# A change to a kernel

A Trainium2 kernel in raw Bass. Each change is traced through the code before it is run; then its result is given, and at the end why.

## The inputs

From the reference program:

~~~python
kernel_name = 'mk_rec_standalone_d1_rec_r8_7afc72'
~~~

The reference program's inputs, by name, type and shape:

~~~text
r_item_seq: int32 [512, 200]
L0_rec_emb: float32 [12500, 128]
L0_rec_W: float32 [128, 384]
L0_rec_U: float32 [128, 384]
L0_rec_b_i: float32 [384]
L0_rec_b_r: float32 [384]
L0_rec_Wout: float32 [128, 100]
L0_rec_bout: float32 [100]
~~~

## The kernel

This version passes the check below.

~~~python
from contextlib import ExitStack
import concourse.bass as bass
from concourse import mybir
F32 = mybir.dt.float32
BF16 = mybir.dt.bfloat16
I32 = mybir.dt.int32
ALU = mybir.AluOpType
ACT = mybir.ActivationFunctionType
AX = mybir.AxisListType
P = 128
BLOCKS = 4
CHAINS = ((0, 1), (2, 3))
WIDTH = 2 * P
RAW = 12
RING = 16
SLOW_STEP = 11
SLOW_BLOCK = 3
BATCH_ROWS = 32
CHUNK = 8
HALF = CHUNK // 2
GROUP = 4
STAGES = 6
AHEAD = 4
PINNED = 1.0e30
def gru(nc: bass.Bass, item_seq, emb_cols, W, U, b_i, b_r, Wout, bout, out):
    BATCH, STEPS = item_seq.shape
    D, ITEMS = emb_cols.shape
    GATES = W.shape[1]
    CLASSES = Wout.shape[1]
    assert D == P and GATES == 3 * D and BATCH == BLOCKS * P and 1 <= RAW <= RING
    TURNS = (STEPS - RAW) // RING
    LEFT = STEPS - RAW - TURNS * RING
    assert SLOW_STEP < min(RAW, LEFT)
    BOTH = range(len(CHAINS))
    TILES = ITEMS // P
    REST = ITEMS - TILES * P
    CHUNKS = TILES // CHUNK
    GROUPS = TILES // GROUP
    PIECES = TILES + 2
    assert TILES == CHUNKS * CHUNK + 1 and TILES == GROUPS * GROUP + 1 and 0 < REST < P
    assert ITEMS <= RING * BLOCKS * GATES
    rows = nc.dram_tensor("rows", [ITEMS + 1 + P, D], F32, kind="Internal").ap()
    row_tiles = rows[0:TILES * P, :].rearrange("(p j) n -> p j n", j=TILES)
    table = nc.dram_tensor("table", [ITEMS + 1 + P, GATES], F32, kind="Internal").ap()
    slow_rows = nc.dram_tensor("slow_rows", [TURNS + 1, P], I32, kind="Internal").ap()
    table_tiles = table[0:TILES * P, :].rearrange("(p j) n -> p j n", j=TILES)
    with ExitStack() as ctx:
        def sb(name, shape, dt=F32):
            return ctx.enter_context(nc.sbuf_tensor(name, shape, dt))
        def sem(name):
            return ctx.enter_context(nc.semaphore(name))
        def per_chain(name):
            return [sem(f"{name}{c}") for c in BOTH]
        def chain_tiles(name):
            return [sb(f"{name}{c}", [P, WIDTH]) for c in BOTH]
        arena = sb("arena", [P, RING * BLOCKS * GATES])
        raw = sb("raw", [P, RAW * BLOCKS * D])
        turned = [sb(f"turned{q}", [P, CHUNK, D]) for q in range(STAGES)]
        turned_last = sb("turned_last", [P, 3, D])
        proj = [sb(f"proj{q}", [P, GROUP, GATES]) for q in range(AHEAD)]
        def ring_row(s, k, g):
            first = (s * BLOCKS + k) * GATES + g * D
            return arena[:, first:first + D]
        def ring_rows(s, k):
            first = (s * BLOCKS + k) * GATES
            return arena[:, first:first + GATES]
        def raw_row(t, k):
            first = (t * BLOCKS + k) * D
            return raw[:, first:first + D]
        SEQS = BLOCKS * STEPS
        assert 4 * SEQS <= RAW * BLOCKS * D
        def scratch(i):
            return raw[:, i * SEQS:(i + 1) * SEQS].rearrange("p (k t) -> p k t", k=BLOCKS)
        item_f, row_f, pad_f, over_f = (scratch(i) for i in range(4))
        seq = sb("seq", [P, BLOCKS, STEPS], I32)
        row_table = sb("row_table", [P, STEPS, BLOCKS], I32)
        slow_numbers = sb("slow_numbers", [1, (TURNS + 1) * P], I32)
        copy_i = sb("copy_i", [P, 1], I32)
        copy_f = sb("copy_f", [P, 1])
        masked = sb("masked", [P, RAW * BLOCKS], BF16)
        pins = sb("pins", [P, P], BF16)
        pad_row = sb("pad_row", [1, GATES])
        pad_raw = sb("pad_raw", [1, D])
        ident = sb("ident", [P, P])
        W_sb = sb("W_sb", [P, GATES])
        U_sb = sb("U_sb", [P, GATES])
        Wout_sb = sb("Wout_sb", [P, CLASSES])
        bout_sb = sb("bout_sb", [P, CLASSES])
        bi = sb("bi", [P, 3])
        br = sb("br", [P, 3])
        b_gates = sb("b_gates", [P, 2])
        xT = chain_tiles("xT")
        h = chain_tiles("h")
        r = chain_tiles("r")
        rh = chain_tiles("rh")
        pre = chain_tiles("pre")
        cand = chain_tiles("cand")
        zh = chain_tiles("zh")
        logits = sb("logits", [P, BLOCKS, CLASSES])
        exps = sb("exps", [P, BLOCKS, CLASSES])
        top = sb("top", [P, BLOCKS])
        total = sb("total", [P, BLOCKS])
        inv_total = sb("inv_total", [P, BLOCKS])
        bank = [ctx.enter_context(nc.psum_tensor(f"bank{i}", [P, 512], F32)) for i in range(8)]
        reset_sum = [bank[4 * c][:, 0:WIDTH] for c in BOTH]
        update_sum = [bank[4 * c + 1][:, 0:WIDTH] for c in BOTH]
        cand_h = [bank[4 * c + 2][:, 0:WIDTH] for c in BOTH]
        cand_x = [bank[4 * c + 2][:, WIDTH:2 * WIDTH] for c in BOTH]
        x_sum = [bank[4 * c + 3][:, 0:WIDTH] for c in BOTH]
        logit_bank = bank[3]
        turn_bank = bank[0:4]
        proj_bank = bank[4:8]
        s_seq = sem("seq_loaded")
        s_w = sem("W_loaded")
        s_params = sem("parameters_loaded")
        s_const = sem("constants_ready")
        s_ident0 = sem("ident_zeroed")
        s_ident = sem("ident_ready")
        s_pins = sem("pins_ready")
        s_idx = sem("index_steps")
        s_copy = sem("copy_row_steps")
        s_setup = sem("setup_steps")
        s_bias = sem("biases_ready")
        s_emb = [sem(f"emb_loaded{q}") for q in range(CHUNKS + 1)]
        s_turned = sem("emb_turned")
        s_tact = sem("turned_copied_scalar")
        s_tdve = sem("turned_copied_vector")
        s_rows = [sem(f"rows_stored{q}") for q in range(STAGES)]
        s_rows_last = sem("last_rows_stored")
        s_proj = sem("projected")
        s_pact = sem("proj_copied_scalar")
        s_pdve = sem("proj_copied_vector")
        s_store = [sem(f"table_stored{q}") for q in range(AHEAD)]
        s_padrow = sem("pad_rows_stored")
        s_slot = [[sem(f"slot{s}_block{k}_gathered") for k in range(BLOCKS)] for s in range(RING)]
        s_slow_rows = sem("slow_rows_stored")
        s_slow_numbers = sem("slow_rows_on_one_partition")
        s_slow = sem("slow_rows_fetched")
        s_x = per_chain("x_turned")
        s_xT = per_chain("xT_ready")
        s_free = per_chain("rows_transposed")
        s_reset = per_chain("reset_summed")
        s_update = per_chain("update_summed")
        s_cand = per_chain("cand_summed")
        s_r = per_chain("r_ready")
        s_z = per_chain("z_ready")
        s_rh = per_chain("rh_ready")
        s_pre = per_chain("pre_ready")
        s_tanh = per_chain("cand_ready")
        s_zh = per_chain("zh_ready")
        s_zc = per_chain("zc_ready")
        s_h = per_chain("h_ready")
        s_logit_ps = sem("logits_summed")
        s_soft = sem("softmax_steps")
        s_exp = sem("exp_ready")
        s_prob = sem("probs_ready")
        s_out = sem("out_stored")
        block = ctx.enter_context(nc.Block())
        def over_table_steps(eng, one_turn):
            with eng.Fori(0, TURNS) as turn:
                one_turn(turn, RING)
            one_turn(TURNS, LEFT)
        def table_stores(q):
            return len(range(q, GROUPS, AHEAD)) + (3 if q == GROUPS % AHEAD else 0)
        def columns(i):
            return arena[:, i * P:min((i + 1) * P, ITEMS)]
        @block.sync
        def _(sp):
            for q in range(CHUNKS):
                sp.dma_start(arena[:, q * CHUNK * P:(q + 1) * CHUNK * P],
                             emb_cols[:, q * CHUNK * P:(q + 1) * CHUNK * P]).then_inc(s_emb[q], 16)
            sp.dma_start(arena[:, CHUNKS * CHUNK * P:ITEMS], emb_cols[:, CHUNKS * CHUNK * P:ITEMS]
                         ).then_inc(s_emb[CHUNKS], 16)
            for q in range(CHUNKS):
                sp.wait_ge(s_tact, q + 1)
                sp.wait_ge(s_tdve, q + 1)
                sp.dma_start(row_tiles[:, q * CHUNK:(q + 1) * CHUNK, :], turned[q % STAGES][:, :, :]
                             ).then_inc(s_rows[q % STAGES], 16)
            sp.wait_ge(s_tact, CHUNKS + 2)
            sp.wait_ge(s_tdve, CHUNKS + 1)
            sp.dma_start(row_tiles[:, TILES - 1, :], turned_last[:, 0, :]).then_inc(s_rows_last, 16)
            sp.dma_start(rows[TILES * P:ITEMS, :], turned_last[0:REST, 1, :]).then_inc(s_rows_last, 16)
            sp.dma_start(rows[ITEMS + 1:ITEMS + 1 + P, :], turned_last[:, 2, :]).then_inc(s_rows_last, 16)
            for g in range(GROUPS):
                sp.wait_ge(s_pact, (g + 1) * (GROUP // 2))
                sp.wait_ge(s_pdve, (g + 1) * (GROUP // 2))
                sp.dma_start(table_tiles[:, g * GROUP:(g + 1) * GROUP, :], proj[g % AHEAD][:, :, :]
                             ).then_inc(s_store[g % AHEAD], 16)
            last = proj[GROUPS % AHEAD]
            s_last = s_store[GROUPS % AHEAD]
            sp.wait_ge(s_pact, GROUPS * (GROUP // 2) + 1)
            sp.dma_start(table_tiles[:, TILES - 1, :], last[:, 0, :]).then_inc(s_last, 16)
            sp.wait_ge(s_pdve, GROUPS * (GROUP // 2) + 1)
            sp.dma_start(table[TILES * P:ITEMS, :], last[0:REST, 1, :]).then_inc(s_last, 16)
            sp.wait_ge(s_pact, GROUPS * (GROUP // 2) + 2)
            sp.dma_start(table[ITEMS + 1:ITEMS + 1 + P, :], last[:, 2, :]).then_inc(s_last, 16)
            with nc.allow_non_contiguous_dma("a column of row numbers for each turn, written once"):
                sp.wait_ge(s_idx, 8)
                sp.dma_start(slow_rows.rearrange("n p -> p n"),
                             row_table[:, RAW + SLOW_STEP:STEPS:RING, SLOW_BLOCK]).then_inc(s_slow_rows, 16)
            sp.wait_ge(s_slow_rows, 16)
            sp.dma_start(slow_numbers[:, :], slow_rows.rearrange("n p -> (n p)").unsqueeze(0)
                         ).then_inc(s_slow_numbers, 16)
            for q in range(AHEAD):
                sp.wait_ge(s_store[q], 16 * table_stores(q))
            sp.wait_ge(s_padrow, 16 * 2)
            sp.wait_ge(s_slow_numbers, 16)
            row = [ctx.enter_context(sp.register(f"row{i}")) for i in range(BATCH_ROWS)]
            def slow_block(turn):
                for first in range(0, P, BATCH_ROWS):
                    sp.load(row, slow_numbers[0:1, bass.ds(turn * P + first, BATCH_ROWS)])
                    if first == 0:
                        if isinstance(turn, int):
                            sp.wait_ge(s_slot[SLOW_STEP][SLOW_BLOCK], 16)
                        else:
                            sp.wait_ge(s_free[1], (turn - 1) * RING + SLOW_STEP + 1)
                    for i in range(BATCH_ROWS):
                        p = first + i
                        sp.dma_start(ring_rows(SLOW_STEP, SLOW_BLOCK)[p:p + 1, :],
                                     table[bass.ds(sp.snap(row[i], min_val=0, max_val=ITEMS + P), 1), :]
                                     ).then_inc(s_slow, 16)
            slow_block(0)
            with sp.Fori(1, TURNS + 1) as turn:
                slow_block(turn)
            sp.wait_ge(s_prob, 1)
            sp.dma_start(out.rearrange("(k p) n -> p k n", p=P), exps[:, :, :]).then_inc(s_out, 16)
            sp.wait_ge(s_out, 16)
        @block.gpsimd
        def _(pool):
            pool.memset(ident[:, :], 0.0).then_inc(s_ident0, 1)
            pool.memset(pins[:, :], 0.0).then_inc(s_ident0, 1)
            pool.wait_ge(s_ident0, 1)
            pool.affine_select(out=ident[:, :], in_=ident[:, :], compare_op=ALU.not_equal, fill=1.0,
                               base=0, pattern=[[-1, P]], channel_multiplier=1).then_inc(s_ident, 1)
            pool.wait_ge(s_ident0, 2)
            pool.affine_select(out=pins[:, :], in_=pins[:, :], compare_op=ALU.not_equal, fill=PINNED,
                               base=0, pattern=[[-1, P]], channel_multiplier=1).then_inc(s_pins, 1)
            pool.iota(copy_i[:, :], pattern=[[1, 1]], base=2, channel_multiplier=1).then_inc(s_copy, 1)
            pool.wait_ge(s_copy, 1)
            pool.tensor_copy(copy_f[:, :], copy_i[:, :]).then_inc(s_copy, 1)
            pool.wait_ge(s_seq, 16)
            pool.tensor_copy(item_f, seq[:, :, :]).then_inc(s_idx, 1)
            pool.wait_ge(s_idx, 1)
            pool.wait_ge(s_copy, 2)
            pool.tensor_scalar(over_f, item_f, float(ITEMS), copy_f[:, 0:1], ALU.is_ge, ALU.mult
                               ).then_inc(s_copy, 1)
            pool.tensor_scalar(row_f, item_f, 0.0, float(ITEMS), ALU.is_lt, ALU.mult).then_inc(s_idx, 1)
            pool.wait_ge(s_idx, 2)
            pool.tensor_tensor(row_f, row_f, item_f, ALU.add).then_inc(s_idx, 1)
            pool.tensor_scalar(pad_f, item_f, 0.0, float(ITEMS), ALU.is_equal, ALU.mult).then_inc(s_idx, 1)
            pool.tensor_scalar(masked[:, :].rearrange("p (t k) -> p t k", k=BLOCKS),
                               item_f[:, :, 0:RAW].rearrange("p k t -> p t k"), 0.0, None, ALU.is_equal
                               ).then_inc(s_pins, 1)
            pool.wait_ge(s_idx, 4)
            pool.tensor_scalar(row_f, row_f, 0.0, float(ITEMS - 1), ALU.max, ALU.min).then_inc(s_idx, 1)
            pool.wait_ge(s_idx, 5)
            pool.tensor_tensor(row_f, row_f, pad_f, ALU.add).then_inc(s_idx, 1)
            pool.wait_ge(s_idx, 6)
            pool.wait_ge(s_copy, 3)
            pool.tensor_tensor(row_f, row_f, over_f, ALU.add).then_inc(s_idx, 1)
            pool.wait_ge(s_idx, 7)
            pool.tensor_copy(row_table[:, :, :], row_f.rearrange("p k t -> p t k")).then_inc(s_idx, 1)
            pool.wait_ge(s_idx, 8)
            pool.wait_ge(s_pins, 2)
            pool.wait_ge(s_padrow, 16 * 2)
            for q in range(STAGES):
                pool.wait_ge(s_rows[q], 16 * len(range(q, CHUNKS, STAGES)))
            pool.wait_ge(s_rows_last, 16 * 3)
            for t in range(RAW):
                for k in range(BLOCKS):
                    pool.indirect_dma_start(
                        raw_row(t, k), None, rows,
                        bass.IndirectOffsetOnAxis(row_table[:, t, k:k + 1], 0)
                    ).then_inc(s_slot[t][k], 16)
            for q in range(AHEAD):
                pool.wait_ge(s_store[q], 16 * table_stores(q))
            for t in range(RAW, STEPS):
                n = t - RAW
                s = n % RING
                for c in BOTH:
                    if n >= RING:
                        pool.wait_ge(s_free[c], n - RING + 1)
                    for k in CHAINS[c]:
                        if (s, k) == (SLOW_STEP, SLOW_BLOCK):
                            continue
                        if n < RAW:
                            pool.wait_ge(s_slot[n][k], 16)
                        pool.indirect_dma_start(
                            ring_rows(s, k), None, table,
                            bass.IndirectOffsetOnAxis(row_table[:, t, k:k + 1], 0)
                        ).then_inc(s_slot[s][k], 16)
        @block.tensor
        def _(pe):
            def project(i):
                if i >= AHEAD:
                    pe.wait_ge((s_pact, s_pdve)[i % 2], (i - AHEAD) // 2 + 1)
                if i < TILES + 1:
                    n = min(P, ITEMS - i * P)
                    cols = columns(i)
                else:
                    n = P
                    cols = arena[:, ITEMS - 1:ITEMS].to_broadcast([P, P])
                pe.matmul(proj_bank[i % AHEAD][0:n, 0:GATES], cols, W_sb[:, :],
                          start=True, stop=True).then_inc(s_proj, 1)
            def turn_tile(b, j, first, n, opens=True):
                cols = arena[:, first:first + n] if n else arena[:, ITEMS - 1:ITEMS].to_broadcast([P, P])
                return pe.matmul(turn_bank[b][0:n or P, j * P:(j + 1) * P], cols, ident[:, :],
                                 start=opens, stop=True, is_transpose=True, skip_group_check=True)
            pe.wait_ge(s_ident, 1)
            pe.wait_ge(s_w, 16)
            for q in range(CHUNKS):
                for half in range(2):
                    if q >= 2:
                        pe.wait_ge((s_tact, s_tdve)[half], q - 1)
                    if half == 0:
                        pe.wait_ge(s_emb[q], 16)
                    for j in range(HALF):
                        last = turn_tile(2 * (q % 2) + half, j, (q * CHUNK + half * HALF + j) * P, P, j == 0)
                    last.then_inc(s_turned, 1)
                project(q)
            pe.wait_ge(s_emb[CHUNKS], 16)
            pe.wait_ge(s_tact, CHUNKS)
            pe.wait_ge(s_tdve, CHUNKS)
            turn_tile(0, 0, (TILES - 1) * P, P).then_inc(s_turned, 1)
            turn_tile(1, 0, TILES * P, REST).then_inc(s_turned, 1)
            turn_tile(2, 0, 0, 0).then_inc(s_turned, 1)
            for i in range(CHUNKS, PIECES):
                project(i)
            def turn_rows(t, c):
                for i, k in enumerate(CHAINS[c]):
                    pe.wait_ge(s_slot[t][k], 16)
                    last = pe.matmul(x_sum[c][:, i * P:(i + 1) * P], raw_row(t, k), ident[:, :],
                                     start=(i == 0), stop=True, is_transpose=True, skip_group_check=True)
                last.then_inc(s_x[c], 1)
            def x_gates(t, c):
                pe.wait_ge(s_xT[c], t + 1)
                pe.matmul(reset_sum[c], W_sb[:, D:2 * D], xT[c][:, :], start=True, stop=False, skip_group_check=True)
                pe.matmul(cand_x[c], W_sb[:, 2 * D:3 * D], xT[c][:, :], start=True, stop=False, skip_group_check=True)
            def x_update(t, c):
                pe.matmul(update_sum[c], W_sb[:, 0:D], xT[c][:, :], start=True, stop=False, skip_group_check=True)
                for i, k in enumerate(CHAINS[c]):
                    n = t * BLOCKS + k
                    pe.matmul(update_sum[c][:, i * P:(i + 1) * P], masked[:, n:n + 1].to_broadcast([P, P]),
                              pins[:, :], start=False, stop=False, skip_group_check=True)
            def transpose_rows(turn, s, c):
                for i, k in enumerate(CHAINS[c]):
                    for n, (dst, g) in enumerate(((reset_sum[c], 1), (cand_x[c], 2))):
                        if n == 0 and (s, k) == (SLOW_STEP, SLOW_BLOCK):
                            pe.wait_ge(s_slow, (turn + 1) * (P * 16))
                        elif n == 0:
                            pe.wait_ge(s_slot[s][k], turn * 16 + (32 if s < RAW else 16))
                        pe.matmul(dst[:, i * P:(i + 1) * P], ring_row(s, k, g), ident[:, :],
                                  start=(i == 0), stop=False, is_transpose=True, skip_group_check=True)
            def transpose_update(s, c):
                for i, k in enumerate(CHAINS[c]):
                    last = pe.matmul(update_sum[c][:, i * P:(i + 1) * P], ring_row(s, k, 0), ident[:, :],
                                     start=(i == 0), stop=False, is_transpose=True, skip_group_check=True)
                last.then_inc(s_free[c], 1)
            def h_gates(t, c):
                pe.wait_ge(s_h[c], t + 1)
                pe.matmul(reset_sum[c], U_sb[:, D:2 * D], h[c][:, :], start=False, stop=True,
                          skip_group_check=True).then_inc(s_reset[c], 1)
                pe.matmul(cand_h[c], U_sb[:, 2 * D:3 * D], h[c][:, :], start=False, stop=True,
                          skip_group_check=True).then_inc(s_cand[c], 1)
            def h_update(c):
                pe.matmul(update_sum[c], U_sb[:, 0:D], h[c][:, :], start=False, stop=True,
                          skip_group_check=True).then_inc(s_update[c], 1)
            pe.wait_ge(s_pact, (PIECES + 1) // 2)
            pe.wait_ge(s_pdve, PIECES // 2)
            pe.wait_ge(s_tact, CHUNKS + 2)
            pe.wait_ge(s_tdve, CHUNKS + 1)
            pe.wait_ge(s_pins, 2)
            pe.wait_ge(s_params, 16 * 5)
            for t in range(RAW):
                turn_rows(t, 0)
                if t > 0:
                    h_gates(t - 1, 1)
                    x_update(t - 1, 1)
                    pe.wait_ge(s_pre[0], t)
                    h_update(1)
                x_gates(t, 0)
                turn_rows(t, 1)
                h_gates(t, 0)
                x_update(t, 0)
                if t > 0:
                    pe.wait_ge(s_pre[1], t)
                h_update(0)
                x_gates(t, 1)
            h_gates(RAW - 1, 1)
            x_update(RAW - 1, 1)
            pe.wait_ge(s_pre[0], RAW)
            h_update(1)
            def one_turn(turn, steps):
                for s in range(steps):
                    t = RAW + turn * RING + s
                    transpose_rows(turn, s, 0)
                    h_gates(t, 0)
                    transpose_update(s, 0)
                    pe.wait_ge(s_pre[1], t)
                    h_update(0)
                    transpose_rows(turn, s, 1)
                    h_gates(t, 1)
                    transpose_update(s, 1)
                    pe.wait_ge(s_pre[0], t + 1)
                    h_update(1)
            over_table_steps(pe, one_turn)
            for c in BOTH:
                pe.wait_ge(s_h[c], STEPS + 1)
                for i, k in enumerate(CHAINS[c]):
                    last = pe.matmul(logit_bank[:, k * CLASSES:(k + 1) * CLASSES],
                                     h[c][:, i * P:(i + 1) * P], Wout_sb[:, :], start=(k == 0),
                                     stop=True, skip_group_check=True)
            last.then_inc(s_logit_ps, 1)
        @block.scalar
        def _(act):
            act.dma_start(W_sb[:, :], W).then_inc(s_w, 16)
            act.dma_start(seq[:, :, :], item_seq.rearrange("(k p) t -> p k t", p=P)).then_inc(s_seq, 16)
            for dst, src in ((U_sb, U), (bi, b_i), (br, b_r), (Wout_sb, Wout), (bout_sb, bout.partition_broadcast(P))):
                act.dma_start(dst[:, :], src).then_inc(s_params, 16)
            act.wait_ge(s_const, 2)
            act.dma_start(rows[ITEMS:ITEMS + 1, :], pad_raw[:, :]).then_inc(s_padrow, 16)
            act.dma_start(table[ITEMS:ITEMS + 1, :], pad_row[:, :]).then_inc(s_padrow, 16)
            def copy_proj(i):
                g = i // GROUP
                act.wait_ge(s_proj, i + 1)
                if g >= AHEAD:
                    act.wait_ge(s_store[g % AHEAD], g // AHEAD * 16)
                act.copy(proj[g % AHEAD][:, i % GROUP, :], proj_bank[i % AHEAD][:, 0:GATES]).then_inc(s_pact, 1)
            for q in range(CHUNKS):
                act.wait_ge(s_turned, 2 * q + 1)
                if q >= STAGES:
                    act.wait_ge(s_rows[q % STAGES], q // STAGES * 16)
                act.copy(turned[q % STAGES][:, 0:HALF, :].rearrange("p j n -> p (j n)"),
                         turn_bank[2 * (q % 2)][:, :]).then_inc(s_tact, 1)
                if q % 2 == 0:
                    copy_proj(q)
            act.wait_ge(s_turned, 2 * CHUNKS + 1)
            act.copy(turned_last[:, 0, :], turn_bank[0][:, 0:D]).then_inc(s_tact, 1)
            act.wait_ge(s_turned, 2 * CHUNKS + 3)
            act.copy(turned_last[:, 2, :], turn_bank[2][:, 0:D]).then_inc(s_tact, 1)
            for i in range(CHUNKS, PIECES, 2):
                copy_proj(i)
            act.wait_ge(s_bias, 1)
            def turned_x(t, c):
                act.wait_ge(s_x[c], t + 1)
                act.copy(xT[c][:, :], x_sum[c]).then_inc(s_xT[c], 1)
            def gates(t, c):
                act.wait_ge(s_reset[c], t + 1)
                act.activation(r[c][:, :], reset_sum[c], ACT.Sigmoid, bias=b_gates[:, 1:2]).then_inc(s_r[c], 1)
                act.wait_ge(s_update[c], t + 1)
                act.activation(update_sum[c], update_sum[c], ACT.Sigmoid, bias=b_gates[:, 0:1]).then_inc(s_z[c], 1)
                act.wait_ge(s_pre[c], t + 1)
                act.activation(cand[c][:, :], pre[c][:, :], ACT.Tanh, bias=bi[:, 2:3]).then_inc(s_tanh[c], 1)
            for t in range(RAW):
                turned_x(t, 0)
                if t > 0:
                    gates(t - 1, 1)
                turned_x(t, 1)
                gates(t, 0)
            gates(RAW - 1, 1)
            def one_turn(turn, steps):
                for s in range(steps):
                    t = RAW + turn * RING + s
                    for c in BOTH:
                        gates(t, c)
            over_table_steps(act, one_turn)
            act.wait_ge(s_soft, 3)
            act.activation(exps[:, :, :], logits[:, :, :], ACT.Exp).then_inc(s_exp, 1)
        @block.vector
        def _(dve):
            dve.memset(pad_raw[:, :], 0.0).then_inc(s_const, 1)
            dve.memset(pad_row[:, :], 0.0).then_inc(s_setup, 1)
            for c in BOTH:
                dve.memset(h[c][:, :], 0.0).then_inc(s_h[c], 1)
            dve.wait_ge(s_setup, 1)
            dve.memset(pad_row[:, 0:D], PINNED).then_inc(s_const, 1)
            def copy_proj(i, n=P):
                g = i // GROUP
                dve.wait_ge(s_proj, i + 1)
                if g >= AHEAD:
                    dve.wait_ge(s_store[g % AHEAD], g // AHEAD * 16)
                dve.tensor_copy(proj[g % AHEAD][0:n, i % GROUP, :], proj_bank[i % AHEAD][0:n, 0:GATES]
                                ).then_inc(s_pdve, 1)
            for q in range(CHUNKS):
                dve.wait_ge(s_turned, 2 * q + 2)
                if q >= STAGES:
                    dve.wait_ge(s_rows[q % STAGES], q // STAGES * 16)
                dve.tensor_copy(turned[q % STAGES][:, HALF:CHUNK, :].rearrange("p j n -> p (j n)"),
                                turn_bank[2 * (q % 2) + 1][:, :]).then_inc(s_tdve, 1)
                if q % 2 == 1:
                    copy_proj(q)
            dve.wait_ge(s_turned, 2 * CHUNKS + 2)
            dve.tensor_copy(turned_last[0:REST, 1, :], turn_bank[1][0:REST, 0:D]).then_inc(s_tdve, 1)
            for i in range(CHUNKS + 1, PIECES, 2):
                copy_proj(i, min(P, ITEMS - i * P))
            dve.wait_ge(s_params, 16 * 5)
            dve.tensor_tensor(b_gates[:, :], bi[:, 0:2], br[:, 0:2], ALU.add).then_inc(s_bias, 1)
            def reset_h(t, c):
                dve.wait_ge(s_cand[c], t + 1)
                dve.wait_ge(s_r[c], t + 1)
                dve.scalar_tensor_tensor(out=rh[c][:, :], in0=cand_h[c], scalar=br[:, 2:3], in1=r[c][:, :],
                                         op0=ALU.add, op1=ALU.mult).then_inc(s_rh[c], 1)
            def new_h(t, c):
                dve.wait_ge(s_zc[c], t + 1)
                dve.tensor_tensor(h[c][:, :], zh[c][:, :], update_sum[c], ALU.subtract).then_inc(s_h[c], 1)
            def rest(t, c):
                dve.wait_ge(s_rh[c], t + 1)
                dve.tensor_tensor(pre[c][:, :], rh[c][:, :], cand_x[c], ALU.add).then_inc(s_pre[c], 1)
                dve.wait_ge(s_z[c], t + 1)
                dve.tensor_tensor(zh[c][:, :], update_sum[c], h[c][:, :], ALU.mult).then_inc(s_zh[c], 1)
                dve.wait_ge(s_zh[c], t + 1)
                dve.wait_ge(s_tanh[c], t + 1)
                dve.scalar_tensor_tensor(out=update_sum[c], in0=update_sum[c], scalar=1.0, in1=cand[c][:, :],
                                         op0=ALU.subtract, op1=ALU.mult).then_inc(s_zc[c], 1)
            def one_step(t):
                reset_h(t, 0)
                if not isinstance(t, int) or t > 0:
                    new_h(t - 1, 1)
                rest(t, 0)
                reset_h(t, 1)
                new_h(t, 0)
                rest(t, 1)
            for t in range(RAW):
                one_step(t)
            def one_turn(turn, steps):
                for s in range(steps):
                    one_step(RAW + turn * RING + s)
            over_table_steps(dve, one_turn)
            new_h(STEPS - 1, 1)
            dve.wait_ge(s_logit_ps, 1)
            dve.tensor_tensor(logits[:, :, :],
                              logit_bank[:, 0:BLOCKS * CLASSES].rearrange("p (k n) -> p k n", k=BLOCKS),
                              bout_sb[:, :].unsqueeze(1).to_broadcast([P, BLOCKS, CLASSES]), ALU.add
                              ).then_inc(s_soft, 1)
            dve.wait_ge(s_soft, 1)
            dve.tensor_reduce(top[:, :], logits[:, :, :], AX.X, ALU.max).then_inc(s_soft, 1)
            dve.wait_ge(s_soft, 2)
            dve.tensor_tensor(logits[:, :, :], logits[:, :, :],
                              top[:, :].unsqueeze(2).to_broadcast([P, BLOCKS, CLASSES]), ALU.subtract
                              ).then_inc(s_soft, 1)
            dve.wait_ge(s_exp, 1)
            dve.tensor_reduce(total[:, :], exps[:, :, :], AX.X, ALU.add).then_inc(s_soft, 1)
            dve.wait_ge(s_soft, 4)
            dve.reciprocal(inv_total[:, :], total[:, :]).then_inc(s_soft, 1)
            dve.wait_ge(s_soft, 5)
            dve.tensor_tensor(exps[:, :, :], exps[:, :, :],
                              inv_total[:, :].unsqueeze(2).to_broadcast([P, BLOCKS, CLASSES]), ALU.mult
                              ).then_inc(s_prob, 1)
_INS = ["r_item_seq", "L0_rec_emb", "L0_rec_W", "L0_rec_U", "L0_rec_b_i", "L0_rec_b_r", "L0_rec_Wout", "L0_rec_bout"]
def kernel(**inputs):
    import numpy as np
    import concourse.bacc as bacc
    from concourse.bass_utils import run_bass_kernel_spmd as run
    nc = bacc.Bacc("TRN2", target_bir_lowering=False, num_devices=1)
    arrays, args = {}, []
    for name in _INS:
        a = np.asarray(inputs[name])
        if name == "L0_rec_emb":
            whole = a.shape[0] // P * P
            tiles = a[:whole].reshape(P, whole // P, -1).transpose(2, 1, 0)
            a = np.concatenate([tiles.reshape(a.shape[1], whole), a[whole:].T], axis=1)
        if name in ("L0_rec_b_i", "L0_rec_b_r"):
            a = a.reshape(3, -1).T
        a = np.ascontiguousarray(a)
        arrays[f"in_{name}"] = a
        args.append(nc.dram_tensor(f"in_{name}", a.shape, mybir.dt.from_np(a.dtype), kind="ExternalInput").ap())
    shape = (inputs["r_item_seq"].shape[0], inputs["L0_rec_Wout"].shape[1])
    out = nc.dram_tensor("out_probs", shape, F32, kind="ExternalOutput").ap()
    gru(nc, *args, out)
    return run(nc, [arrays], core_ids=[0]).results[0]["out_probs"]
~~~

## The check

Each version is built for the chip and then run in the instruction-level simulator with its race detector on. The run must end, and the outputs must be finite and agree with the reference within bounds. A version can fail by a data race, a semaphore race, a deadlock, NaN or inf, wrong values, a read of memory that it has not written, or a refusal by the build. The simulator fills memory that was never written with NaN and refuses most reads of bytes that still belong to an earlier tile.

## Change 1, to the kernel above

~~~diff
--- before.py
+++ after.py
@@ -4,6 +4,7 @@
 F32 = mybir.dt.float32
 BF16 = mybir.dt.bfloat16
 I32 = mybir.dt.int32
+U8 = mybir.dt.uint8
 ALU = mybir.AluOpType
 ACT = mybir.ActivationFunctionType
 AX = mybir.AxisListType
@@ -43,6 +44,8 @@
     row_tiles = rows[0:TILES * P, :].rearrange("(p j) n -> p j n", j=TILES)
     table = nc.dram_tensor("table", [ITEMS + 1 + P, GATES], F32, kind="Internal").ap()
     slow_rows = nc.dram_tensor("slow_rows", [TURNS + 1, P], I32, kind="Internal").ap()
+    ROW_BYTES = 4 * GATES
+    table_bytes = table.rearrange("r n -> (r n)").unsqueeze(0).bitcast(U8)
     table_tiles = table[0:TILES * P, :].rearrange("(p j) n -> p j n", j=TILES)
     with ExitStack() as ctx:
         def sb(name, shape, dt=F32):
@@ -205,10 +208,13 @@
                 sp.wait_ge(s_store[q], 16 * table_stores(q))
             sp.wait_ge(s_padrow, 16 * 2)
             sp.wait_ge(s_slow_numbers, 16)
-            row = [ctx.enter_context(sp.register(f"row{i}")) for i in range(BATCH_ROWS)]
+            slot = ring_rows(SLOW_STEP, SLOW_BLOCK).bitcast(U8)
             def slow_block(turn):
                 for first in range(0, P, BATCH_ROWS):
-                    sp.load(row, slow_numbers[0:1, bass.ds(turn * P + first, BATCH_ROWS)])
+                    _, offset = nc.values_load_multi_w_load_instructions(
+                        slow_numbers[0:1, bass.ds(turn * P + first, BATCH_ROWS)], engines=[sp.engine],
+                        min_val=0, max_val=(ITEMS + P) * ROW_BYTES,
+                        skip_runtime_bounds_check_because="row numbers are clamped where they are made")
                     if first == 0:
                         if isinstance(turn, int):
                             sp.wait_ge(s_slot[SLOW_STEP][SLOW_BLOCK], 16)
@@ -216,8 +222,7 @@
                             sp.wait_ge(s_free[1], (turn - 1) * RING + SLOW_STEP + 1)
                     for i in range(BATCH_ROWS):
                         p = first + i
-                        sp.dma_start(ring_rows(SLOW_STEP, SLOW_BLOCK)[p:p + 1, :],
-                                     table[bass.ds(sp.snap(row[i], min_val=0, max_val=ITEMS + P), 1), :]
+                        sp.dma_start(slot[p:p + 1, :], table_bytes[:, bass.ds(offset[i], ROW_BYTES)]
                                      ).then_inc(s_slow, 16)
             slow_block(0)
             with sp.Fori(1, TURNS + 1) as turn:
~~~

### Trace

1. The diff, hunk by hunk.
   - The import hunk adds `U8 = mybir.dt.uint8`.
   - The DRAM hunk adds `ROW_BYTES = 4 * GATES` and `table_bytes`, a `[1, bytes]` uint8 view of `table`.
   - The register hunk drops the 32 named registers and adds `slot`, a uint8 view of ring slot 11, block 3, in `arena`.
   - The load hunk replaces `sp.load(row, ...)` by `nc.values_load_multi_w_load_instructions(...)` on the same 32 entries of `slow_numbers`, with the range 0 to `(ITEMS + P) * ROW_BYTES` and no runtime bounds check.
   - The DMA hunk replaces a slice of `table` by row with `table_bytes[:, bass.ds(offset[i], ROW_BYTES)]`, and the destination with `slot[p:p + 1, :]`. Semaphore `s_slow` and its increment of 16 are untouched.

2. Shapes of the views. GATES = 384, so `ROW_BYTES` is 1536. `table` has ITEMS + 129 rows; flattened, it is `[1, (ITEMS + 129) * 384]` fp32, and as uint8 the last dim is `(ITEMS + 129) * 1536`. `ring_rows(11, 3)` covers columns (11*4+3)*384 = 18048 to 18431 of `arena`, 384 fp32 per partition, thus 1536 uint8. `slot[p:p+1, :]` is `[1, 1536]`, and the source is `[1, 1536]`. Sizes and dtypes match, so the DMA needs no cast; the Trainium skill's DMA page keeps casts for GpSimd, and none arises here on the sync queue. A 1-byte operand may start at any address, so no alignment rule refuses it.

3. The declared range. The largest declared start is `(ITEMS + P) * 1536`, and adding 1536 gives `(ITEMS + 129) * 1536`, exactly the end of the view. A static bound closes. This range says that `offset[i]` is meant to be a byte offset. Who makes the value a byte offset?

4. The producers of `slow_numbers`.
   - On GpSimd, `row_f` becomes the item plus ITEMS for negative items, clamped by `0.0, float(ITEMS - 1)`, then `pad_f` adds ITEMS for item 0, or `over_f` adds the copy term.
   - `pool.tensor_copy(row_table[:, :, :], row_f.rearrange("p k t -> p t k"))` writes int32 row numbers.
   - Sync stores the column `row_table[:, RAW + SLOW_STEP:STEPS:RING, SLOW_BLOCK]` to `slow_rows`, then reads it into `slow_numbers`.
   - No line multiplies by 1536. The same `row_table` also feeds `bass.IndirectOffsetOnAxis(row_table[:, t, k:k + 1], 0)` on `rows` and `table`, where the unit is a row.
   
   So `slow_numbers` holds row numbers, 0 to ITEMS + P.

5. The consumer. Could the new slice scale the index itself? `table_bytes` is `[1, bytes]` with a last-dim step of one uint8 element. `bass.ds(offset[i], ROW_BYTES)` on that dim starts at `offset[i]` elements, that is bytes. The former slice `table[bass.ds(..., 1), :]` indexed the row dim, whose step is 384 fp32. The loaded value goes into the slice with no arithmetic between; `min_val` and `max_val` declare a range and do not scale. For row number 7 the new source starts at byte 7 rather than 10752; for row 1000 it starts at byte 1000, inside row 0, rather than at 1536000. Every fetch with a nonzero row number takes the wrong bytes.

6. The trips.
   - First: `slow_block(0)`, first = 0, partitions 0 to 31 get bytes from their row numbers; three more batches complete 128 DMAs.
   - Middle: turn 1 waits `s_free[1] >= 0 + 11 + 1 = 12`, then repeats the same mistake.
   - Last: turn TURNS does so too.
   - Readers: `transpose_rows` waits `s_slow` at `(turn + 1) * 2048`, and 128 DMAs at 16 give 2048 a turn. The count agrees, so no hang, and the wrong bytes are consumed at step 11 of each turn for block 3, chain 1.

7. What do the wrong bytes hold? ITEMS is at most 24576, so starts lie in about the first 17 table rows, all written before the `s_store` waits preceding these loads; they are neither unwritten nor out of bounds. The row numbers follow the items, so about three quarters of them are not multiples of 4. Each such fp32 is then stitched from bytes of two neighbours. Shifted by one byte, the exponent is the low seven bits of the next value's low mantissa byte plus the current sign bit; shifted by two or three, it is again mostly mantissa bits. The exponent is therefore close to uniform, and all ones comes about once in 256.

8. Does that reach NaN? A misaligned row has 384 values, so about 1.5 have an all-ones exponent, nearly all with a nonzero mantissa, thus NaN. About 96 of the 128 partitions are misaligned, giving some 140 NaN per turn in slot 11, block 3. `transpose_update` puts them in `update_sum[1]`, `transpose_rows` in `reset_sum[1]` and `cand_x[1]`. The `U_sb` matmul adds to the sums, and NaN stays NaN. The update path then gives `update_sum` NaN through Sigmoid, `zh` NaN and `h[1]` NaN. On the next step `h_gates` contracts over D and spreads it through all hidden units of that sequence. The logits, `exps` and `out` of many block 3 sequences end as NaN. Finite wrong numbers exist too, of magnitudes up to 1e38, but NaN comes along with them.

9. Remaining places. Register reuse: each batch's 32 values are loaded on the same engine that issues the 32 DMAs using them. The loads still precede the `first == 0` wait and still follow `sp.wait_ge(s_slow_numbers, 16)`. The slot write is still guarded by `s_slot[11][3] >= 16` while raw rows are being gathered, and by `s_free[1]` later. Four calls per body ask for 32 registers each, live only through their batch; the printed lines show no shortage. No new race appears.

10. Weighing. The unscaled row number used as a byte offset is certain on every schedule. Its effect is misaligned fp32 bits with NaN in almost every fetch, ahead of plain finite disagreement. A build refusal through the register helper is possible but unsupported by the printed lines. The forecast is failure by NaN, with finite wrong values as the alternative.

Verdict before the run: it produces NaN or inf (chance of passing: 4 in 100).

### Result

The version produced NaN or inf.

~~~text
NonfiniteError: unnamed has 9 nan elements, 0.0274658203125%
~~~

## Trying a fix

Step 5 found this: row numbers serve as byte offsets, so misaligned floats decode as NaN. The message's 9 NaN at 0.0274658203125% imply 32768 elements, likely one `[P, WIDTH]` operand, 128 * 256. A repair can multiply by `ROW_BYTES` before `slow_rows`, leaving `row_table` in rows for the gathers.

~~~diff
--- before.py
+++ after.py
@@ -199,7 +199,7 @@
             sp.dma_start(table[ITEMS + 1:ITEMS + 1 + P, :], last[:, 2, :]).then_inc(s_last, 16)
             with nc.allow_non_contiguous_dma("a column of row numbers for each turn, written once"):
-                sp.wait_ge(s_idx, 8)
+                sp.wait_ge(s_idx, 9)
                 sp.dma_start(slow_rows.rearrange("n p -> p n"),
-                             row_table[:, RAW + SLOW_STEP:STEPS:RING, SLOW_BLOCK]).then_inc(s_slow_rows, 16)
+                             seq[:, 0, 0:TURNS + 1]).then_inc(s_slow_rows, 16)
             sp.wait_ge(s_slow_rows, 16)
             sp.dma_start(slow_numbers[:, :], slow_rows.rearrange("n p -> (n p)").unsqueeze(0)
@@ -266,5 +266,8 @@
             pool.wait_ge(s_idx, 7)
             pool.tensor_copy(row_table[:, :, :], row_f.rearrange("p k t -> p t k")).then_inc(s_idx, 1)
-            pool.wait_ge(s_idx, 8)
+            pool.tensor_scalar(seq[:, 0, 0:TURNS + 1],
+                               row_f[:, SLOW_BLOCK, RAW + SLOW_STEP:STEPS:RING],
+                               float(ROW_BYTES), None, ALU.mult).then_inc(s_idx, 1)
+            pool.wait_ge(s_idx, 9)
             pool.wait_ge(s_pins, 2)
             pool.wait_ge(s_padrow, 16 * 2)
~~~

The 128 numbers per turn become multiples of 1536, exact in fp32 because 1536 is 3 * 512 and three times a row number stays below 2^24. `seq` is dead after `s_idx` 1, so no space is added. Both waits move to 9, which also keeps the raw gathers off `row_f`. The remaining risks are the fp32-to-int32 output of `tensor_scalar` and a second fault behind the NaN, such as the uint8 view or register use. Chance of passing: 88 in 100.

The patched version passed the check.

The run confirms that scaling the numbers by `ROW_BYTES` cures the fault, with `row_table` still in rows; the patched version was not run on a chip. The flat byte view and the load helper stay. What it gives up is the item numbers in `seq[:, 0, 0:TURNS + 1]`, which nothing reads afterwards. Multiplying `offset[i]` in the slice, with `max_val=ITEMS + P`, is another place, not tried.

## Why change 1 failed

A slice counts its start in elements of the dimension it cuts, as the two slices in the code show. Before the change, `table[bass.ds(..., 1), :]` cut the row dimension, whose step of 384 fp32 supplied the factor of 1536 bytes. The uint8 view has a step of one byte, so the value itself has to carry that factor.

A chip would fetch the same wrong bytes; the addresses follow from the code (not run).

The trace in hindsight. Step 10's "NaN in almost every fetch" is false by the trace's own numbers: by step 7 a quarter of the fetches are aligned and splice nothing, and at step 8's 1.5 per misaligned row about a fifth of the others hold no NaN. Steps 4 and 5 decided it and hold. Step 6's 2048 per turn and step 7's 17 rows recount correctly. Step 7's three quarters and step 8's "some 140 NaN per turn" rest on a guessed input distribution: 96 × 384 / 256 is 144 over three gates, about 48 for one gate, against 9 reported in one tensor. The message confirms NaN but not that density. Step 9 is wrong that `s_slot[11][3]` guards the first slot write: the gather it counts fills `raw`, not `arena`, and the embedding columns in `arena` end before the slot's columns begin. That `out` ends as NaN is not shown by the message. The register doubt in step 10 is settled: the failing version built and ran until the NaN check, and the patched version passed with the same helper and loads.

To carry over. When a DMA slice moves from a row-indexed view to a flat byte view, follow the runtime index back to its producer and check that it reaches the slice in bytes, so that a row number has been scaled by the row's bytes somewhere on the way; a declared range scales nothing.
